# A change to a kernel

A Trainium2 kernel in raw Bass. Each change is traced through the code before it is run; then its result is given, and at the end why.

## The kernel

This version passes the check below. Parts that the changes do not touch are left out, as marked.

~~~python
from contextlib import ExitStack
import concourse.bass as bass
import numpy as np
from concourse import mybir
B = 1024
NF = 39
D = 32
K1 = 128
HALF = K1 // 2
K2 = 128
DC = 16
T1, T2 = 512, 256
P = 128
TILES = B // P
PAIRS = 4
GT = 512
GB = GT // D
QUAD = P // D
PARTS = 3
COPIES = P // NF
KX = COPIES * NF
HM = (NF + 1) // 2
IN_HALF = (HM, NF - HM)
GI = NF
GR = HALF + GI
GQ = 32
BLOCKS = [(0, 12, 0, 0, 0), (12, 24, 0, GQ, 0), (24, 36, 0, 2 * GQ, 0), (36, NF, 0, 3 * GQ, 0),
          (GQ, NF, GQ, 3 * GQ, NF - 36)]
GSLOTS = 12
NARR = 5
NPROD = 7
CH = 4
CHUNKS = D // CH
# ... lines 34 to 37 left out
I32 = mybir.dt.int32
ARRAYS_OF = [(0, 1), (1, 2), (1, 3), (0, 2), (2, 3), (0, 3), (0, 4)]
LAST_USE = [max(k for k, of in enumerate(ARRAYS_OF) if a in of) for a in range(NARR)]
# ... lines 41 to 45 left out
def rows_each(rows):
    each = -(-rows // P)
    return each if rows % each == 0 else None
def looked_up(table_rows):
    fits = [f for f, rows in enumerate(table_rows) if rows_each(rows) and rows_each(rows) <= LOOKUP_PARTS]
    return fits[-LOOKUPS:]
def pieces():
    out = [(a, c * NF, base[a], NF) for a in range(1, 4) for c, base in enumerate(BASE_SETS)]
    return out + [(4, 0, LEFT_STEP, NF), (4, NF, 0, NF)]
def plan_products():
    fields = [[r % NF for r in range(KX)]] + [[None] * KX for _ in range(1, NARR)]
    for a, row, field, rows in pieces():
        fields[a][row:row + rows] = [(field + r) % NF for r in range(rows)]
    pair = [[(i, j) for i, j in zip(fields[a], fields[b]) if j is not None] for a, b in ARRAYS_OF]
    assert len({(min(p), max(p)) for rows in pair for p in rows}) == sum(map(len, pair)) == NF * (NF + 1) // 2
    return pair
ROWS_OF = [len(rows) for rows in plan_products()]
def constants():
    part = {"ident": np.eye(P, dtype=np.float32)}
    for each in range(1, LOOKUP_PARTS + 1):
        part[f"row{each}"] = (np.arange(P)[:, None] * each + np.arange(each)).astype(np.float32)
    part["mask"] = np.repeat((np.arange(P)[:, None] // D == np.arange(QUAD)).astype(np.float32), GI, 1)
    return part
def columns_of(part):
    at, out = 0, {}
    for name, a in part.items():
# ... lines 72 to 102 stand in the diff
    lookups = looked_up(table_rows)
    with ExitStack() as ctx:
        def sb(name, shape, dt=F32):
            return ctx.enter_context(nc.sbuf_tensor(name, shape, dt))
        def bank(name):
            return ctx.enter_context(nc.psum_tensor(name, [P, 512], F32))
        def sem(name):
# ... lines 110 to 119 stand in the diff
        w_top3 = sb("w_top3", [P, T2 // P])
# ... lines 121 to 130 stand in the diff
        x_apart = sb("x_apart", [P, 2, 2 * QUAD, QUAD * GI])
        m_sum = sb("m_sum", [P, HM, P])
        g_sum = sb("g_sum", [P, GSLOTS, P])
        z2 = sb("z2", [P, P])
        z1_odd = sb("z1_odd", [HALF, P])
        z1_dense = sb("z1_dense", [HALF + DC, 2, P])
        h1 = sb("h1", [P, T1 // P, P])
        h2 = sb("h2", [P, T2 // P, P])
        y = sb("y", [1, 2, P])
        room = prod[:, :, :, :].rearrange("p s k n -> p (s k n)")
        places = [rows_each(table_rows[f]) * D for f in lookups]
        width = sum(places)
        def spread(of):
            return [of[0:table_rows[f] // rows_each(table_rows[f]), sum(places[:i]):sum(places[:i + 1])]
                    for i, f in enumerate(lookups)]
        tables = spread(room[:, 0:width])
        tables_rest = spread(room[:, width:2 * width])
        at = 2 * width
        table_parts = []
        for k in range(PARTS):
            table_parts.append(spread(room[:, at:at + width // 2].bitcast(BF16)))
            at += width // 2
        head_ids = room[:, at:at + len(lookups) * P]
# ... lines 154 to 159 stand in the diff
        turned = bank("turned")
        misc = bank("misc")
        gram = ctx.enter_context(nc.psum_tensor("gram", [P, 2, 512], F32))
        def cf(name):
            return const[:, cols[name][0]:cols[name][1]]
        s_ids = sem("s_ids")
        s_const = sem("s_const")
        s_wpair = sem("s_wpair")
        s_wlayer2 = sem("s_wlayer2")
        s_wtop = sem("s_wtop")
        s_dense = [sem("s_dense0"), sem("s_dense1")]
# ... lines 171 to 180 stand in the diff
        table_hi = sem("table_hi")
        table_rest = sem("table_rest")
        table_mid = sem("table_mid")
        table_lo = sem("table_lo")
        one_hot_ready = sem("one_hot_ready")
        lookup_done = sem("lookup_done")
# ... lines 187 to 192 stand in the diff
        h1_done = sem("h1_done")
        h1_ready = sem("h1_ready")
        h2_done = sem("h2_done")
# ... lines 196 to 204 stand in the diff
        htt_done = sem("htt_done")
        hx_hidden = sem("hx_hidden")
        xsel_done = sem("xsel_done")
        hx_fields = sem("hx_fields")
        apart_ready = sem("apart_ready")
# ... lines 210 to 219 stand in the diff
            sp.dma_start(ids[:, :, :], ap["ids"].rearrange("(t p) f -> p t f", p=P)).then_inc(s_ids, 16)
            sp.dma_start(head_ids_int[:, :], ap["head_ids"].partition_broadcast(P)).then_inc(s_head_ids, 16)
            sp.dma_start(const[:, :], ap["const"]).then_inc(s_const, 16)
            for i, f in enumerate(lookups):
# ... lines 224 to 233 stand in the diff
            sp.dma_start(w_top2[:, :, :], ap["W_top2"].rearrange("(k p) n -> p k n", p=P)).then_inc(s_wtop, 16)
# ... lines 235 to 344 stand in the diff
                for m in range(GSLOTS):
                    c = m % 2
# ... lines 347 to 381 stand in the diff
                pe.wait_ge(table_lo, i + 1)
                for c in range(each):
                    for k in range(PARTS):
                        last = nc.tensor.matmul(acc[:, i % 2, (i // 2) * D:(i // 2 + 1) * D],
                                                one_hot[i % 2][0:rows, c * P:(c + 1) * P],
                                                table_parts[k][i][:, c * D:(c + 1) * D],
                                                start=(c == 0 and k == 0), stop=(c == each - 1 and k == PARTS - 1))
# ... lines 389 to 524 stand in the diff
                act.wait_ge(table_rest, i + 1)
                nc.scalar.activation(table_parts[1][i], tables_rest[i], copy).then_inc(table_mid, 1)
            act.wait_ge(lookup_done, len(lookups))
# ... lines 528 to 586 stand in the diff
            nc.vector.memset(g_sum[:, :, :], 0.0).then_inc(zeroed, 1)
            nc.vector.memset(h2[:, 0, 0:1], 0.0).then_inc(xt_ready, 1)
            def match_ids(i):
                each = rows_each(table_rows[lookups[i]])
# ... lines 591 to 593 left out
                its = head_ids[0:rows, i * P:(i + 1) * P].rearrange("p (c b) -> p c b", c=1).to_broadcast([rows, each, P])
                row = cf(f"row{each}")[0:rows, :].rearrange("p (c b) -> p c b", b=1).to_broadcast([rows, each, P])
                nc.vector.tensor_tensor(one_hot[i % 2][0:rows, 0:each * P].rearrange("p (c b) -> p c b", c=each),
                                        its, row, ALU.is_equal).then_inc(one_hot_ready, 1)
            dve.wait_ge(s_const, 16)
            dve.wait_ge(head_ids_ready, 1)
            for i in range(len(lookups)):
                dve.wait_ge(table_hi, i + 1)
                nc.vector.tensor_tensor(tables_rest[i], tables[i], table_parts[0][i], ALU.subtract).then_inc(table_rest, 1)
                match_ids(i)
# ... lines 604 to 675 stand in the diff
    def rows(a):
        return np.asarray(a)
    lookups = looked_up([inputs[f"tbl_{f}"].shape[0] for f in range(NF)])
    w1 = rows(inputs["L0_rec_W1"]).reshape(NF, NF, K1)
    w_pair = np.zeros((P, NPROD, HALF), np.float32)
    w_pair_turned = np.zeros((P, NPROD, HALF), np.float32)
    for t, held in enumerate(plan_products()):
        for r, (i, j) in enumerate(held):
            w_pair[r, t] = w1[i, j, :HALF]
            if i != j:
                w_pair_turned[r, t] = w1[j, i, :HALF]
    w2 = rows(inputs["L0_rec_W2"]).reshape(NF, HALF, K2)
    w_layer2 = np.zeros((P, HM, K2), np.float32)
    for i in range(NF):
        par, m = i // HM, i % HM
        w_layer2[par * HALF:(par + 1) * HALF, m] = w2[i]
    w_final1 = np.zeros((P, GSLOTS, HALF), np.float32)
    w_final1_turned = np.zeros((P, GSLOTS, HALF), np.float32)
    for lo, hi, row, part, slot in BLOCKS:
        of = list(range(row, min(row + GQ, NF)))
        for c in range(lo, hi):
            w_final1[part:part + len(of), slot + c - lo] = w1[c, of, HALF:]
            if c >= GQ and row == 0:
                w_final1_turned[part:part + len(of), slot + c - lo] = w1[of, c, HALF:]
    arrays = {
        "ids": rows(inputs["ids"]),
        "head_ids": np.ascontiguousarray(rows(inputs["ids"])[:P, lookups].T).reshape(-1),
        "const": np.concatenate(list(constants().values()), 1),
        "w_pair": w_pair, "w_pair_turned": w_pair_turned, "w_layer2": w_layer2, "w_final1": w_final1,
        "w_final1_turned": w_final1_turned,
# ... lines 706 to 720 left out
~~~

## The check

Each version is built for the chip and then run in the instruction-level simulator with its race detector on. The run must end, and the outputs must be finite and agree with the reference within bounds. A version can fail by a data race, a semaphore race, a deadlock, NaN or inf, wrong values, a read of memory that it has not written, or a refusal by the build. The simulator fills memory that was never written with NaN and refuses most reads of bytes that still belong to an earlier tile.

## Change 1, to the kernel above

~~~diff
--- before.py
+++ after.py
@@ -72,31 +72,6 @@
         out[name] = (at, at + a.shape[1])
         at += a.shape[1]
     return out, at
-class Tile:
-    def __init__(self, eng, reg, mul, add, slot, known, first=False, last=False):
-        self.eng, self.reg, self.mul, self.add, self.known = eng, reg, mul, add, known
-        self.slot, self.first, self.last = slot, first, last
-        self.turn = None if last else PAIRS - 1 if first else PAIRS - 2
-    def linear(self, by, plus):
-        if self.reg is None:
-            return by * self.add + plus
-        key = (by * self.mul, by * self.add + plus)
-        if key not in self.known:
-            self.known[key] = self.eng.snap(self.reg * key[0] + key[1])
-        return self.known[key]
-    def pairs(self, q):
-        return self.linear(PAIRS, q)
-    def starts(self, q, back=1):
-        return self.first and q < back
-    def tiles(self, n):
-        return self.linear(1, n)
-def over_tiles(eng, body):
-    body(Tile(eng, None, 0, 0, 0, {}, first=True))
-    with eng.Fori(0, (TILES - 2) // 2) as it:
-        known = {}
-        body(Tile(eng, it, 2, 1, 1, known))
-        body(Tile(eng, it, 2, 2, 0, known))
-    body(Tile(eng, None, 0, TILES - 1, 1, {}, last=True))
 def build(nc, ap, out):
     cols, ncols = columns_of(constants())
     table_rows = [ap[f"tbl_{f}"].shape[0] for f in range(NF)]
@@ -110,10 +85,8 @@
             return ctx.enter_context(nc.semaphore(name))
         const = sb("const", [P, ncols])
         w_pair = sb("w_pair", [P, NPROD, HALF])
-        w_pair_turned = sb("w_pair_turned", [P, NPROD, HALF])
         w_layer2 = sb("w_layer2", [P, HM, K2])
         w_final1 = sb("w_final1", [P, GSLOTS, HALF])
-        w_final1_turned = sb("w_final1_turned", [P, GSLOTS, HALF])
         w_top1_z2 = sb("w_top1_z2", [P, T1])
         w_top1_z1 = sb("w_top1_z1", [HALF + DC, T1])
         w_top2 = sb("w_top2", [P, T1 // P, T2])
@@ -121,10 +94,9 @@
         b_top1 = sb("b_top1", [P, T1 // P])
         b_top2 = sb("b_top2", [P, T2 // P])
         ids = sb("ids", [P, TILES, NF], I32)
-        ids_now = sb("ids_now", [P, 2, NF], I32)
         x = sb("x", [P, 2, NF, D])
         xt = sb("xt", [KX, 2, P * D])
-        arrays = sb("arrays", [KX, NARR - 1, 2 * GT])
+        arrays = sb("arrays", [KX, 2, NARR - 1, 2 * GT])
         prod = sb("prod", [P, 2, NPROD, 2 * GT])
         hidden_t = sb("hidden_t", [P, GT])
         hx = sb("hx", [P, 2, 2 * QUAD, GR])
@@ -154,6 +126,10 @@
         at += len(lookups) * P
         one_hot = [room[:, at + i * LOOKUP_PARTS * P // 2:at + (i + 1) * LOOKUP_PARTS * P // 2].bitcast(BF16)
                    for i in range(2)]
+        early = arrays[:, :, :, :].rearrange("p s a n -> p (s a n)")
+        w_pair_turned = early[:, 0:NPROD * HALF].rearrange("p (k n) -> p k n", n=HALF)
+        w_final1_turned = m_sum[:, 0:GSLOTS * HALF // P, :].rearrange("p m b -> p (m b)")\
+                                                           .rearrange("p (k n) -> p k n", n=HALF)
         head_ids_int = sb("head_ids_int", [P, len(lookups) * P], I32)
         acc = ctx.enter_context(nc.psum_tensor("acc", [P, 2, 512], F32))
         fresh = [bank("fresh0"), bank("fresh1")]
@@ -171,10 +147,9 @@
         gathered = [sem("gathered0"), sem("gathered1")]
         head_gathered = sem("head_gathered")
         zeroed = sem("zeroed")
+        apart_zeroed = sem("apart_zeroed")
         w_ready = sem("w_ready")
         final1_ready = sem("final1_ready")
-        ids_copied = sem("ids_copied")
-        gather_go = sem("gather_go")
         s_head_ids = sem("s_head_ids")
         s_table = [sem(f"s_table{i}") for i in range(len(lookups))]
         head_ids_ready = sem("head_ids_ready")
@@ -187,6 +162,8 @@
         looked_up_kept = sem("looked_up_kept")
         xtr_done = sem("xtr_done")
         xt_ready = sem("xt_ready")
+        xt_copied = sem("xt_copied")
+        first_copied = sem("first_copied")
         z_done = sem("z_done")
         z2_ready = sem("z2_ready")
         z1_ready = sem("z1_ready")
@@ -196,9 +173,8 @@
         h2_ready = sem("h2_ready")
         y_done = sem("y_done")
         y_ready = sem("y_ready")
-        y_out = sem("y_out")
-        xt_copied = [sem(f"xt_copied{q}") for q in range(PAIRS)]
-        array_ready = [None] + [sem(f"array_ready{a}") for a in range(1, NARR)]
+        y_out = [sem("y_out0"), sem("y_out1")]
+        array_ready = [None] + [[sem(f"array_ready{a}_{s}") for s in range(2)] for a in range(1, NARR)]
         prod_ready = [sem(f"prod_ready{k}") for k in range(NPROD)]
         main_done = sem("main_done")
         hidden_ready = sem("hidden_ready")
@@ -210,10 +186,11 @@
         gram_done = [sem("gram_done_a"), sem("gram_done_b")]
         last_kept = sem("last_kept")
         sums_kept = [sem("sums_kept_a"), sem("sums_kept_b")]
-        def gather_count(n, t):
-            if n.reg is None:
-                return 16 * NF * ((n.add + t + 1) // 2)
-            return n.eng.snap(n.reg * (16 * NF) + 16 * NF * ((n.add + t + 1) // 2))
+        def copied(eng, t, q):
+            if t == q == 0:
+                eng.wait_ge(first_copied, 16 * (COPIES - 1))
+            else:
+                eng.wait_ge(xt_copied, 16 * (COPIES - 1) * (t + 1))
         block = ctx.enter_context(nc.Block())
         @block.sync
         def _(sp):
@@ -224,10 +201,10 @@
                 sp.dma_start(tables[i], ap[f"tbl_{f}"].rearrange("(p c) d -> p (c d)", c=rows_each(table_rows[f])))\
                   .then_inc(s_table[i], 16)
             sp.dma_start(w_pair[:, :, :], ap["w_pair"]).then_inc(s_wpair, 16)
-            sp.dma_start(w_pair_turned[:, :, :], ap["w_pair_turned"]).then_inc(s_wpair, 16)
+            sp.dma_start(w_pair_turned, ap["w_pair_turned"][0:KX]).then_inc(s_wpair, 16)
             sp.dma_start(w_layer2[:, :, :], ap["w_layer2"]).then_inc(s_wlayer2, 16)
             sp.dma_start(w_final1[:, :, :], ap["w_final1"]).then_inc(s_wlayer2, 16)
-            sp.dma_start(w_final1_turned[:, :, :], ap["w_final1_turned"]).then_inc(s_wlayer2, 16)
+            sp.dma_start(w_final1_turned, ap["w_final1_turned"]).then_inc(s_wlayer2, 16)
             sp.dma_start(w_top1_z1[0:HALF, :], ap["W_top1"][0:HALF, :]).then_inc(s_wtop, 16)
             sp.dma_start(w_top1_z2[:, :], ap["W_top1"][HALF:HALF + K2, :]).then_inc(s_wtop, 16)
             sp.dma_start(w_top1_z1[HALF:, :], ap["W_top1"][HALF + K2:, :]).then_inc(s_wtop, 16)
@@ -235,110 +212,92 @@
             sp.dma_start(w_top3[:, :], ap["W_top3"]).then_inc(s_wtop, 16)
             sp.dma_start(b_top1[:, :], ap["b_top1"]).then_inc(s_wtop, 16)
             sp.dma_start(b_top2[:, :], ap["b_top2"]).then_inc(s_wtop, 16)
-            both = 16 * (COPIES - 1)
-            def copy_fields(n, q):
-                tokens = slice(q * 2 * GT, (q + 1) * 2 * GT)
+            def build_arrays(t, q):
+                quarter = PAIRS * t + q
+                if q == 0 or quarter == 1:
+                    copied(sp, t, q)
+                if quarter == 0:
+                    sp.wait_ge(w_ready, 1)
+                for a, row, field, rows in pieces():
+                    if quarter >= 2:
+                        sp.wait_ge(prod_ready[LAST_USE[a]], 2 * (quarter - 1))
+                    sp.dma_start(arrays[row:row + rows, quarter % 2, a - 1, :],
+                                 xt[field:field + rows, t % 2, q * 2 * GT:(q + 1) * 2 * GT])\
+                      .then_inc(array_ready[a][quarter % 2], 16)
+            def copy_fields(t, lo, hi, done):
+                sp.wait_ge(xt_ready, CHUNKS * (t + 1) + 1)
                 for c in range(1, COPIES):
-                    sp.dma_start(xt[c * NF:(c + 1) * NF, n.slot, tokens], xt[0:NF, n.slot, tokens])\
-                      .then_inc(xt_copied[q], 16)
-            def build_arrays(n, q, ahead=True):
-                for i, (a, row, field, rows) in enumerate(pieces()):
-                    if i == 1 and q + 1 < PAIRS and ahead:
-                        sp.wait_ge(xt_copied[q + 1], n.linear(both, both))
-                    elif not n.starts(q):
-                        sp.wait_ge(prod_ready[LAST_USE[a]], n.pairs(q))
-                    sp.dma_start(arrays[row:row + rows, a - 1, :],
-                                 xt[field:field + rows, n.slot, q * 2 * GT:(q + 1) * 2 * GT]).then_inc(array_ready[a], 16)
-            def tile(n):
-                sp.wait_ge(xt_ready, n.linear(CHUNKS, CHUNKS + 1))
-                copy_fields(n, 0)
-                sp.wait_ge(xt_copied[0], n.linear(both, both))
-                if n.first:
-                    build_arrays(n, 0, ahead=False)
-                    copy_fields(n, 1)
-                    sp.wait_ge(xt_copied[1], both)
-                else:
-                    copy_fields(n, 1)
-                    build_arrays(n, 0)
-                copy_fields(n, 2)
-                copy_fields(n, 3)
-                for q in range(1, PAIRS):
-                    build_arrays(n, q)
-            over_tiles(sp, tile)
-            sp.wait_ge(y_out, 16 * TILES)
+                    sp.dma_start(xt[c * NF:(c + 1) * NF, t % 2, lo:hi], xt[0:NF, t % 2, lo:hi]).then_inc(done, 16)
+            copy_fields(0, 0, 2 * GT, first_copied)
+            copy_fields(0, 2 * GT, P * D, xt_copied)
+            for t in range(TILES):
+                for q in range(PAIRS):
+                    build_arrays(t, q)
+                    if q == 3 and t + 1 < TILES:
+                        copy_fields(t + 1, 0, P * D, xt_copied)
+            sp.wait_ge(y_out[0], 16 * TILES // 2)
+            sp.wait_ge(y_out[1], 16 * TILES // 2)
         @block.gpsimd
         def _(pool):
             pool.wait_ge(s_ids, 16)
-            def tile(n):
-                if not n.first:
-                    pool.wait_ge(xt_ready, n.linear(CHUNKS, 1 - CHUNKS))
-                pool.tensor_copy(ids_now[:, n.slot, :], ids[:, bass.ds(n.tiles(0), 1), :].rearrange("p a f -> p (a f)"))\
-                    .then_inc(ids_copied, 1)
-                pool.wait_ge(ids_copied, n.tiles(1))
-                pool.sem_inc(gather_go, 1)
+            for t in range(TILES):
+                if t >= 2:
+                    pool.wait_ge(xt_ready, CHUNKS * (t - 1) + 1)
                 for f in range(NF):
-                    if n.first and f in lookups:
+                    if t == 0 and f in lookups:
                         continue
-                    done = gathered[n.slot]
-                    if n.first:
+                    done = gathered[t % 2]
+                    if t == 0:
                         done = head_gathered
                     pool.indirect_dma_start(
-                        out=x[:, n.slot, f, :], out_offset=None, in_=ap[f"tbl_{f}"],
-                        in_offset=bass.IndirectOffsetOnAxis(ap=ids_now[:, n.slot, f:f + 1], axis=0),
+                        out=x[:, t % 2, f, :], out_offset=None, in_=ap[f"tbl_{f}"],
+                        in_offset=bass.IndirectOffsetOnAxis(ap=ids[:, t, f:f + 1], axis=0),
                     ).then_inc(done, 16)
-            over_tiles(pool, tile)
         @block.tensor
         def _(pe):
-            def transposes(n, t, c):
-                if n.reg is not None:
-                    nc.tensor.transpose(fresh[c % 2][:, 0:P], x[:, (n.slot + t) % 2, 0:P // D, :].rearrange("p f d -> p (f d)"),
-                                        cf("ident"))
+            def transposes(t, c):
                 for i in range(CH):
-                    last = nc.tensor.transpose(fresh[c % 2][0:NF, i * P:(i + 1) * P], x[:, (n.slot + t) % 2, :, c * CH + i],
-                                               cf("ident"))
+                    last = nc.tensor.transpose(fresh[c % 2][0:NF, i * P:(i + 1) * P], x[:, t % 2, :, c * CH + i], cf("ident"))
                 last.then_inc(xtr_done, 1)
-            def hidden(n, q, k):
-                if k == 0 and not n.starts(q, back=2):
-                    pe.wait_ge(hidden_ready, n.pairs(q - 1))
-                pe.wait_ge(prod_ready[k], n.pairs(q + 1))
+            def hidden(quarter, k):
+                if k == 0 and quarter >= 2:
+                    pe.wait_ge(hidden_ready, quarter - 1)
                 rows = ROWS_OF[k]
                 for g in range(2):
-                    last = nc.tensor.matmul(acc[g * HALF:(g + 1) * HALF, q % 2, :], w_pair[0:rows, k, :],
-                                            prod[0:rows, q % 2, k, g * GT:(g + 1) * GT],
+                    pe.wait_ge(prod_ready[k], 2 * quarter + g + 1)
+                    last = nc.tensor.matmul(acc[g * HALF:(g + 1) * HALF, quarter % 2, :], w_pair[0:rows, k, :],
+                                            prod[0:rows, quarter % 2, k, g * GT:(g + 1) * GT],
                                             start=(k == 0), stop=(k == NPROD - 1))
                 if k == NPROD - 1:
                     last.then_inc(main_done, 1)
-            def turn_hidden(n, q):
-                if not n.starts(q):
-                    pe.wait_ge(hx_fields, n.pairs(q + 1))
-                pe.wait_ge(hidden_ready, n.pairs(q + 1))
+            def turn_hidden(quarter):
+                if quarter + 1 < PAIRS * TILES or quarter >= 1:
+                    pe.wait_ge(hx_fields, quarter + 1)
+                pe.wait_ge(hidden_ready, quarter + 1)
                 for u in range(QUAD):
                     last = nc.tensor.transpose(turned[:, u * P:(u + 1) * P], hidden_t[:, u * P:(u + 1) * P], cf("ident"))
                 last.then_inc(htt_done, 1)
-            def turn_fields(n, q):
+            def turn_fields(t, q):
+                if PAIRS * t + q >= 1:
+                    pe.wait_ge(hx_hidden, PAIRS * t + q)
                 for u in range(2 * QUAD):
                     at = q * 2 * GT + (u % 2) * GT + (u // 2) * P
-                    last = nc.tensor.transpose(turned[:, u * GI:(u + 1) * GI], xt[0:NF, n.slot, at:at + P],
+                    last = nc.tensor.transpose(turned[:, u * GI:(u + 1) * GI], xt[0:NF, t % 2, at:at + P],
                                                cf("ident")[0:NF, 0:NF])
                 last.then_inc(xsel_done, 1)
-            def gram_sums(n, q, g, at_end=False):
-                pe.wait_ge(hx_hidden, n.pairs(q + 1))
-                pe.wait_ge(hx_fields, n.pairs(q + 1))
-                pe.wait_ge(apart_ready, n.pairs(q + 1))
-                sums = gram
-                if at_end and g == 0:
-                    sums = acc
-                elif at_end:
-                    pe.wait_ge(sums_kept[1], n.pairs(q))
-                elif g == 1 or not n.starts(q):
-                    pe.wait_ge(sums_kept[1 - g], n.pairs(q + g))
+            def gram_sums(quarter, g, sums=gram):
+                pe.wait_ge(hx_hidden, quarter + 1)
+                pe.wait_ge(hx_fields, quarter + 1)
+                pe.wait_ge(apart_ready, quarter + 1)
+                if sums is gram and (g == 1 or quarter >= 1):
+                    pe.wait_ge(sums_kept[1 - g], quarter + g)
                 for u in range(QUAD):
                     last = nc.tensor.matmul(sums[0:GR, u // 2, (u % 2) * QUAD * GI:(u % 2 + 1) * QUAD * GI],
-                                            hx[:, q % 2, 2 * u + g, :], x_apart[:, q % 2, 2 * u + g, :],
+                                            hx[:, quarter % 2, 2 * u + g, :], x_apart[:, quarter % 2, 2 * u + g, :],
                                             start=True, stop=True)
                 last.then_inc(gram_done[g], 1)
-            def layer2(n):
-                pe.wait_ge(sums_kept[1], n.pairs(0))
+            def layer2(t):
+                pe.wait_ge(sums_kept[1], PAIRS * (t + 1))
                 for m in range(HM):
                     nc.tensor.matmul(misc[:, 0:P], w_layer2[:, m, :], m_sum[:, m, :],
                                      start=(m == 0), stop=(m == HM - 1))
@@ -347,35 +306,30 @@
                     last = nc.tensor.matmul(misc[c * HALF:(c + 1) * HALF, P:2 * P], w_final1[:, m, :],
                                             g_sum[:, m, :], start=(m < 2), stop=(m >= GSLOTS - 2))
                 last.then_inc(z_done, 1)
-            def tower1(n):
-                slot = 1 - n.slot
-                pe.wait_ge(z2_ready, n.tiles(0))
-                pe.wait_ge(s_dense[slot], dense_loads(n))
+            def tower1(t):
+                pe.wait_ge(z2_ready, t + 1)
+                pe.wait_ge(s_dense[t % 2], 16 * (t // 2 + 1))
                 for c in range(T1 // P):
                     nc.tensor.matmul(misc[:, c * P:(c + 1) * P], w_top1_z2[:, c * P:(c + 1) * P], z2[:, :],
                                      start=True, stop=False)
                     if c == 0:
-                        pe.wait_ge(z1_ready, n.tiles(0))
+                        pe.wait_ge(z1_ready, t + 1)
                     last = nc.tensor.matmul(misc[:, c * P:(c + 1) * P], w_top1_z1[:, c * P:(c + 1) * P],
-                                            z1_dense[:, slot, :], start=False, stop=True)
+                                            z1_dense[:, t % 2, :], start=False, stop=True)
                 last.then_inc(h1_done, 1)
-            def tower2(n):
-                pe.wait_ge(h1_ready, n.tiles(0))
+            def tower2(t):
+                pe.wait_ge(h1_ready, t + 1)
                 for c in range(T2 // P):
                     for k in range(T1 // P):
                         last = nc.tensor.matmul(misc[:, c * P:(c + 1) * P], w_top2[:, k, c * P:(c + 1) * P], h1[:, k, :],
                                                 start=(k == 0), stop=(k == T1 // P - 1))
                 last.then_inc(h2_done, 1)
-            def tower3(n):
-                pe.wait_ge(h2_ready, n.tiles(0))
+            def tower3(t):
+                pe.wait_ge(h2_ready, t + 1)
                 for k in range(T2 // P):
                     last = nc.tensor.matmul(misc[0:1, 0:P], w_top3[:, k:k + 1], h2[:, k, :],
                                             start=(k == 0), stop=(k == T2 // P - 1))
                 last.then_inc(y_done, 1)
-            def dense_loads(n):
-                if n.reg is None:
-                    return 16 * ((n.add - 1) // 2 + 1)
-                return n.eng.snap(n.reg * 16 + 16 * ((n.add - 1) // 2 + 1))
             for i, f in enumerate(lookups):
                 rows, each = tables[i].shape[0], rows_each(table_rows[f])
                 pe.wait_ge(one_hot_ready, i + 1)
@@ -389,136 +343,143 @@
                 last.then_inc(lookup_done, 1)
             for _ in range(WARM_UP):
                 nc.tensor.matmul(fresh[0][:, 0:ncols], cf("ident"), const[:, :], start=True, stop=True)
-            first = Tile(pe, None, 0, 0, 0, {}, first=True)
             pe.wait_ge(looked_up_kept, len(lookups))
             pe.wait_ge(head_gathered, 16 * (NF - len(lookups)))
             for c in range(CHUNKS):
                 if c >= 2:
                     pe.wait_ge(xt_ready, c)
-                transposes(first, 0, c)
+                transposes(0, c)
             pe.wait_ge(w_ready, 1)
             pe.wait_ge(s_wlayer2, 3 * 16)
             pe.wait_ge(final1_ready, 1)
             pe.wait_ge(s_wtop, 7 * 16)
-            def pair(n, q):
-                tower = not n.first
-                def chunk(c):
-                    if n.turn and q == (n.turn if c >= CHUNKS // 2 else n.turn - 1):
-                        if c == 0:
-                            pe.wait_ge(gathered[1 - n.slot], gather_count(n, 1))
-                        pe.wait_ge(xt_ready, n.linear(CHUNKS, CHUNKS + c))
-                        transposes(n, 1, c)
-                chunk(4)
-                if not n.starts(q, back=2):
-                    gram_sums(n, q - 2, 1)
-                chunk(5)
-                if not n.starts(q):
-                    turn_hidden(n, q - 1)
-                hidden(n, q, 0)
-                chunk(6)
-                hidden(n, q, 1)
-                chunk(7)
-                if tower and q == 3:
-                    tower2(n)
-                hidden(n, q, 2)
-                if tower and q == 1:
-                    layer2(n)
-                if not n.starts(q):
-                    gram_sums(n, q - 1, 0)
-                turn_fields(n, q)
-                chunk(0)
-                hidden(n, q, 3)
-                chunk(1)
-                hidden(n, q, 4)
-                chunk(2)
-                hidden(n, q, 5)
-                if tower and q == 1:
-                    tower1(n)
-                if tower and q == 3:
-                    tower3(n)
-                chunk(3)
-                hidden(n, q, 6)
-            def tile(n):
+            def next_fields(t, c):
+                if c == 0:
+                    pe.wait_ge(gathered[(t + 1) % 2], 16 * NF * ((t + 1 + 1) // 2))
+                pe.wait_ge(xt_ready, CHUNKS * (t + 1) + c)
+                transposes(t + 1, c)
+            def quarter_of(t, q):
+                now = PAIRS * t + q
+                turn = t + 1 < TILES and q in (1, 2)
+                c = (q - 1) * CHUNKS // 2
+                if now >= 2:
+                    gram_sums(now - 2, 1)
+                if turn:
+                    next_fields(t, c)
+                    next_fields(t, c + 1)
+                hidden(now, 0)
+                hidden(now, 1)
+                if now >= 1:
+                    turn_hidden(now - 1)
+                if turn:
+                    next_fields(t, c + 2)
+                if t >= 1 and q == 3:
+                    tower2(t - 1)
+                hidden(now, 2)
+                hidden(now, 3)
+                if t >= 1 and q == 1:
+                    layer2(t - 1)
+                if t >= 1 and q == 2:
+                    tower1(t - 1)
+                if now >= 1:
+                    gram_sums(now - 1, 0)
+                turn_fields(t, q)
+                if turn:
+                    next_fields(t, c + 3)
+                hidden(now, 4)
+                hidden(now, 5)
+                hidden(now, 6)
+                if t >= 1 and q == 3:
+                    tower3(t - 1)
+            for t in range(TILES):
                 for q in range(PAIRS):
-                    pair(n, q)
-            over_tiles(pe, tile)
-            end = Tile(pe, None, 0, TILES, 0, {})
-            gram_sums(end, -2, 1)
-            turn_hidden(end, -1)
-            gram_sums(end, -1, 0, at_end=True)
+                    quarter_of(t, q)
+            end = PAIRS * TILES
+            gram_sums(end - 2, 1)
+            turn_hidden(end - 1)
+            gram_sums(end - 1, 0, acc)
             pe.wait_ge(last_kept, 1)
-            gram_sums(end, -1, 1, at_end=True)
+            gram_sums(end - 1, 1)
             pe.wait_ge(last_kept, 3)
-            layer2(end)
-            pe.wait_ge(z2_ready, end.tiles(0))
-            tower1(end)
-            tower2(end)
-            tower3(end)
+            layer2(TILES - 1)
+            tower1(TILES - 1)
+            tower2(TILES - 1)
+            tower3(TILES - 1)
         @block.scalar
         def _(act):
             copy = ACT.Copy
             act.wait_ge(s_head_ids, 16)
             nc.scalar.activation(head_ids, head_ids_int[:, :], copy).then_inc(head_ids_ready, 1)
-            def keep_transposes(n, t, c):
-                slot = (n.slot + t) % 2
-                act.wait_ge(xtr_done, n.linear(CHUNKS, CHUNKS * t + c + 1))
-                if c == 0 and not n.first:
-                    act.wait_ge(prod_ready[NPROD - 1], n.pairs(0))
-                    act.wait_ge(xsel_done, n.pairs(0))
-                at = xt[0:NF, slot, :].rearrange("p (b d) -> p b d", d=D)[:, :, c * CH:(c + 1) * CH]
+            def keep_transposes(t, c):
+                act.wait_ge(xtr_done, CHUNKS * t + c + 1)
+                if c == 0 and t >= 2:
+                    act.wait_ge(prod_ready[NPROD - 1], 2 * PAIRS * (t - 1))
+                    act.wait_ge(xsel_done, PAIRS * (t - 1))
+                at = xt[0:NF, t % 2, :].rearrange("p (b d) -> p b d", d=D)[:, :, c * CH:(c + 1) * CH]
                 nc.scalar.activation(at, fresh[c % 2][0:NF, :].rearrange("p (d b) -> p b d", d=CH), copy).then_inc(xt_ready, 1)
-            def keep_hidden(n, q):
-                act.wait_ge(main_done, n.pairs(q + 1))
-                nc.scalar.activation(hidden_t[:, :], acc[:, q % 2, :], copy).then_inc(hidden_ready, 1)
-            def keep_turned_hidden(n, q):
-                act.wait_ge(htt_done, n.pairs(q + 1))
-                nc.scalar.activation(hx[:, q % 2, :, 0:HALF], turned[:, :].rearrange("p (u j) -> p u j", j=HALF), copy)\
+            def keep_hidden(quarter):
+                act.wait_ge(main_done, quarter + 1)
+                if quarter >= 1:
+                    act.wait_ge(htt_done, quarter)
+                nc.scalar.activation(hidden_t[:, :], acc[:, quarter % 2, :], copy).then_inc(hidden_ready, 1)
+            def keep_turned_hidden(quarter):
+                act.wait_ge(htt_done, quarter + 1)
+                nc.scalar.activation(hx[:, quarter % 2, :, 0:HALF], turned[:, :].rearrange("p (u j) -> p u j", j=HALF), copy)\
                     .then_inc(hx_hidden, 1)
-            def keep_fields(n, q):
-                act.wait_ge(xsel_done, n.pairs(q + 1))
-                nc.scalar.activation(hx[:, q % 2, :, HALF:GR],
+            def keep_fields(quarter):
+                act.wait_ge(xsel_done, quarter + 1)
+                if quarter >= 2:
+                    act.wait_ge(gram_done[1], quarter - 1)
+                nc.scalar.activation(hx[:, quarter % 2, :, HALF:GR],
                                      turned[:, 0:2 * QUAD * GI].rearrange("p (u i) -> p u i", i=GI), copy)\
                     .then_inc(hx_fields, 1)
-            def keep_sums(n, q, g, blocks=BLOCKS, of=gram):
-                act.wait_ge(gram_done[g], n.pairs(q + 1))
-                src = of[:, :, 0:2 * QUAD * GI].rearrange("p h (b i) -> p h b i", i=GI)
-                at = (q % PAIRS) * 2 * GB + g * GB
+            def keep_sums(quarter, g, blocks=BLOCKS, of=gram):
+                act.wait_ge(gram_done[g], quarter + 1)
+                if quarter == 0 and g == 0:
+                    act.wait_ge(final1_ready, 1)
+                if quarter % PAIRS == 0 and g == 0 and quarter >= PAIRS:
+                    act.wait_ge(z_done, quarter // PAIRS)
+                src = of[:, :, 0:2 * QUAD * GI].rearrange("p h (b i) -> p i h b", i=GI)
+                at = (quarter % PAIRS) * 2 * GB + g * GB
                 for half, fields in enumerate(IN_HALF):
                     to = m_sum[half * HALF:(half + 1) * HALF, 0:fields, at:at + GB]
-                    last = nc.scalar.activation(to.rearrange("p m (h b) -> p h b m", h=2),
-                                                src[0:HALF, :, :, half * HM:half * HM + fields], copy)
+                    last = nc.scalar.activation(to.rearrange("p m (h b) -> p m h b", h=2),
+                                                src[0:HALF, half * HM:half * HM + fields, :, :], copy)
                 for lo, hi, row, part, slot in blocks:
                     rows = min(GQ, NF - row)
                     to = g_sum[part:part + rows, slot:slot + hi - lo, at:at + GB]
-                    last = nc.scalar.activation(to.rearrange("p m (h b) -> p h b m", h=2),
-                                                src[HALF + row:HALF + row + rows, :, :, lo:hi], copy)
+                    last = nc.scalar.activation(to.rearrange("p m (h b) -> p m h b", h=2),
+                                                src[HALF + row:HALF + row + rows, lo:hi, :, :], copy)
                 last.then_inc(sums_kept[g], 1)
-            def keep_z(n):
-                act.wait_ge(z_done, n.tiles(0))
+            def keep_z(t):
+                act.wait_ge(z_done, t + 1)
                 nc.scalar.activation(z1_odd[:, :], misc[HALF:P, P:2 * P], copy)
-                nc.scalar.activation(z1_dense[0:HALF, 1 - n.slot, :], misc[0:HALF, P:2 * P], copy)
+                nc.scalar.activation(z1_dense[0:HALF, t % 2, :], misc[0:HALF, P:2 * P], copy)
                 nc.scalar.activation(z2[:, :], misc[:, 0:P], copy).then_inc(z2_ready, 1)
-            def relu1(n):
-                act.wait_ge(h1_done, n.tiles(0))
+            def relu1(t):
+                act.wait_ge(h1_done, t + 1)
                 for c in range(T1 // P):
                     last = nc.scalar.activation(h1[:, c, :], misc[:, c * P:(c + 1) * P], ACT.Relu,
                                                 bias=b_top1[:, c:c + 1])
                 last.then_inc(h1_ready, 1)
-            def relu2(n):
-                act.wait_ge(h2_done, n.tiles(0))
+            def relu2(t):
+                act.wait_ge(h2_done, t + 1)
                 for c in range(T2 // P):
                     last = nc.scalar.activation(h2[:, c, :], misc[:, c * P:(c + 1) * P], ACT.Relu,
                                                 bias=b_top2[:, c:c + 1])
                 last.then_inc(h2_ready, 1)
-            def keep_y(n):
-                act.wait_ge(y_done, n.tiles(0))
-                nc.scalar.activation(y[0:1, 1 - n.slot, :], misc[0:1, 0:P], copy).then_inc(y_ready, 1)
-            def load_dense(n):
-                act.dma_start(z1_dense[HALF:, n.slot, :], ap["dense_t"][:, bass.ds(n.linear(P, 0), P)])\
-                   .then_inc(s_dense[n.slot], 16)
-            def store_y(n):
-                act.wait_ge(y_ready, n.tiles(0))
-                act.dma_start(out[:, bass.ds(n.linear(P, -P), P)], y[0:1, 1 - n.slot, :]).then_inc(y_out, 16)
+            def keep_y(t):
+                act.wait_ge(y_done, t + 1)
+                if t >= 2:
+                    act.wait_ge(y_out[t % 2], 16 * (t // 2))
+                nc.scalar.activation(y[0:1, t % 2, :], misc[0:1, 0:P], copy).then_inc(y_ready, 1)
+            def load_dense(t):
+                if t >= 2:
+                    act.wait_ge(h1_done, t - 1)
+                act.dma_start(z1_dense[HALF:, t % 2, :], ap["dense_t"][:, t * P:(t + 1) * P]).then_inc(s_dense[t % 2], 16)
+            def store_y(t):
+                act.wait_ge(y_ready, t + 1)
+                act.dma_start(out[:, t * P:(t + 1) * P], y[0:1, t % 2, :]).then_inc(y_out[t % 2], 16)
             for i in range(len(lookups)):
                 act.wait_ge(s_table[i], 16)
                 nc.scalar.activation(table_parts[0][i], tables[i], copy).then_inc(table_hi, 1)
@@ -528,59 +489,55 @@
             for i, f in enumerate(lookups):
                 nc.scalar.activation(x[:, 0, f, :], acc[:, i % 2, (i // 2) * D:(i // 2 + 1) * D], copy)\
                   .then_inc(looked_up_kept, 1)
-            first = Tile(act, None, 0, 0, 0, {}, first=True)
             act.wait_ge(zeroed, 2)
             for c in range(CHUNKS):
-                keep_transposes(first, 0, c)
+                keep_transposes(0, c)
             act.wait_ge(s_wtop, 7 * 16)
-            def pair(n, q):
-                tower = not n.first
-                def chunk(c):
-                    if n.turn and q == (n.turn if c >= CHUNKS // 2 else n.turn - 1):
-                        keep_transposes(n, 1, c)
+            def quarter_of(t, q):
+                now = PAIRS * t + q
+                turn = t + 1 < TILES and q in (1, 2)
+                c = (q - 1) * CHUNKS // 2
                 if q == 0:
-                    load_dense(n)
-                if not n.starts(q):
-                    keep_hidden(n, q - 1)
-                chunk(4)
-                chunk(5)
-                if not n.starts(q):
-                    keep_turned_hidden(n, q - 1)
-                if not n.starts(q, back=2):
-                    keep_sums(n, q - 2, 1)
-                chunk(6)
-                chunk(7)
-                if tower and q == 3:
-                    relu2(n)
-                if tower and q == 1:
-                    keep_z(n)
-                keep_fields(n, q)
-                chunk(0)
-                if not n.starts(q):
-                    keep_sums(n, q - 1, 0)
-                chunk(1)
-                chunk(2)
-                if tower and q == 1:
-                    relu1(n)
-                if tower and q == 3:
-                    keep_y(n)
-                    store_y(n)
-                chunk(3)
-            def tile(n):
+                    load_dense(t)
+                if now >= 1:
+                    keep_hidden(now - 1)
+                if turn:
+                    keep_transposes(t + 1, c)
+                    keep_transposes(t + 1, c + 1)
+                if now >= 2:
+                    keep_sums(now - 2, 1)
+                if now >= 1:
+                    keep_turned_hidden(now - 1)
+                if turn:
+                    keep_transposes(t + 1, c + 2)
+                if t >= 1 and q == 3:
+                    relu2(t - 1)
+                if t >= 1 and q == 1:
+                    keep_z(t - 1)
+                if t >= 1 and q == 2:
+                    relu1(t - 1)
+                keep_fields(now)
+                if turn:
+                    keep_transposes(t + 1, c + 3)
+                if now >= 1:
+                    keep_sums(now - 1, 0)
+                if t >= 1 and q == 3:
+                    keep_y(t - 1)
+                    store_y(t - 1)
+            for t in range(TILES):
                 for q in range(PAIRS):
-                    pair(n, q)
-            over_tiles(act, tile)
-            end = Tile(act, None, 0, TILES, 0, {})
-            keep_hidden(end, -1)
-            keep_turned_hidden(end, -1)
-            keep_sums(end, -2, 1, [])
-            keep_sums(end, -1, 0, [], acc)
-            keep_sums(end, -1, 1, [])
-            keep_z(end)
-            relu1(end)
-            relu2(end)
-            keep_y(end)
-            store_y(end)
+                    quarter_of(t, q)
+            end = PAIRS * TILES
+            keep_hidden(end - 1)
+            keep_turned_hidden(end - 1)
+            keep_sums(end - 2, 1, [])
+            keep_sums(end - 1, 0, [], acc)
+            keep_sums(end - 1, 1, [])
+            keep_z(TILES - 1)
+            relu1(TILES - 1)
+            relu2(TILES - 1)
+            keep_y(TILES - 1)
+            store_y(TILES - 1)
         @block.vector
         def _(dve):
             nc.vector.memset(m_sum[:, HM - 1, :], 0.0).then_inc(zeroed, 1)
@@ -604,72 +561,69 @@
                 dve.wait_ge(table_mid, i + 1)
                 nc.vector.tensor_tensor(table_parts[2][i], tables_rest[i], table_parts[1][i], ALU.subtract)\
                   .then_inc(table_lo, 1)
+            nc.vector.memset(x_apart[:, :, :, :], 0.0).then_inc(apart_zeroed, 1)
             dve.wait_ge(s_wpair, 2 * 16)
-            nc.vector.tensor_tensor(w_pair[:, :, :], w_pair[:, :, :], w_pair_turned[:, :, :], ALU.add).then_inc(w_ready, 1)
+            nc.vector.tensor_tensor(w_pair[0:KX, :, :], w_pair[0:KX, :, :], w_pair_turned, ALU.add).then_inc(w_ready, 1)
             dve.wait_ge(s_wlayer2, 3 * 16)
-            nc.vector.tensor_tensor(w_final1[:, :, :], w_final1[:, :, :], w_final1_turned[:, :, :], ALU.add)\
+            nc.vector.tensor_tensor(w_final1[:, :, :], w_final1[:, :, :], w_final1_turned, ALU.add)\
               .then_inc(final1_ready, 1)
-            def multiply(n, q, k0, k1):
-                tile_of, pair_of = divmod(q, PAIRS)
-                slot = (n.slot + tile_of) % 2
-                both = 16 * (COPIES - 1)
-                dve.wait_ge(xt_copied[pair_of], n.linear(both, both * (tile_of + 1)))
-                if not n.starts(q, back=2):
-                    dve.wait_ge(main_done, n.pairs(q - 1))
+            def multiply(quarter, k0, k1):
+                t, q = divmod(quarter, PAIRS)
+                copied(dve, t, q)
+                if quarter >= 2:
+                    dve.wait_ge(main_done, quarter - 1)
                 for k in range(k0, k1):
                     rows = ROWS_OF[k]
                     operands = []
                     for of in ARRAYS_OF[k]:
                         if of:
                             loads = 16 * len([p for p in pieces() if p[0] == of])
-                            dve.wait_ge(array_ready[of], n.linear(PAIRS * loads, (q + 1) * loads))
-                            operands.append(arrays[0:rows, of - 1, :])
+                            dve.wait_ge(array_ready[of][quarter % 2], loads * (quarter // 2 + 1))
+                            operands.append(arrays[0:rows, quarter % 2, of - 1, :])
                         else:
-                            operands.append(xt[0:rows, slot, pair_of * 2 * GT:(pair_of + 1) * 2 * GT])
-                    nc.vector.tensor_tensor(prod[0:rows, q % 2, k, :], *operands, ALU.mult).then_inc(prod_ready[k], 1)
-            def set_apart(n, q):
-                dve.wait_ge(hx_fields, n.pairs(q + 1))
-                src = hx[:, q % 2, :, HALF:GR]
-                mask = cf("mask").rearrange("p (b i) -> p b i", i=GI)
+                            operands.append(xt[0:rows, t % 2, q * 2 * GT:(q + 1) * 2 * GT])
+                    for g in range(2):
+                        lo, hi = g * GT, (g + 1) * GT
+                        nc.vector.tensor_tensor(prod[0:rows, quarter % 2, k, lo:hi], operands[0][:, lo:hi],
+                                                operands[1][:, lo:hi], ALU.mult).then_inc(prod_ready[k], 1)
+            def set_apart(quarter):
+                dve.wait_ge(hx_fields, quarter + 1)
+                if quarter >= 2:
+                    dve.wait_ge(gram_done[1], quarter - 1)
                 for b in range(QUAD):
-                    last = nc.vector.tensor_tensor(
-                        x_apart[:, q % 2, :, b * GI:(b + 1) * GI], src,
-                        mask[:, b:b + 1, :].to_broadcast([P, 2 * QUAD, GI]), ALU.mult)
+                    last = nc.vector.tensor_copy(
+                        x_apart[b * D:(b + 1) * D, quarter % 2, :, b * GI:(b + 1) * GI],
+                        hx[b * D:(b + 1) * D, quarter % 2, :, HALF:GR])
                 last.then_inc(apart_ready, 1)
-            def add_z1(n):
-                dve.wait_ge(z2_ready, n.tiles(0))
-                z1 = z1_dense[0:HALF, 1 - n.slot, :]
-                nc.vector.tensor_tensor(z1, z1, z1_odd[:, :], ALU.add)\
-                  .then_inc(z1_ready, 1)
-            multiply(Tile(dve, None, 0, 0, 0, {}, first=True), 0, 0, NPROD)
-            def pair(n, q):
-                more = not (n.last and q == PAIRS - 1)
-                if q == PAIRS - 1:
-                    set_apart(n, q)
+            def add_z1(t):
+                dve.wait_ge(z2_ready, t + 1)
+                z1 = z1_dense[0:HALF, t % 2, :]
+                nc.vector.tensor_tensor(z1, z1, z1_odd[:, :], ALU.add).then_inc(z1_ready, 1)
+            dve.wait_ge(apart_zeroed, 1)
+            multiply(0, 0, NPROD)
+            for t in range(TILES):
+                for q in range(PAIRS):
+                    now = PAIRS * t + q
+                    more = now + 1 < PAIRS * TILES
+                    if more and q != PAIRS - 1:
+                        multiply(now + 1, 0, 5)
+                    set_apart(now)
+                    if t >= 1 and q == 1:
+                        add_z1(t - 1)
                     if more:
-                        multiply(n, q + 1, 0, NPROD)
-                else:
-                    multiply(n, q + 1, 0, 5)
-                    if not n.first and q == 1:
-                        add_z1(n)
-                    set_apart(n, q)
-                    multiply(n, q + 1, 5, NPROD)
-            def tile(n):
-                for q in range(PAIRS):
-                    pair(n, q)
-            over_tiles(dve, tile)
-            end = Tile(dve, None, 0, TILES, 0, {})
-            for q, g, of in ((-2, 1, gram), (-1, 0, acc), (-1, 1, gram)):
-                dve.wait_ge(gram_done[g], end.pairs(q + 1))
-                src = of[:, :, 0:2 * QUAD * GI].rearrange("p h (b i) -> p h b i", i=GI)
-                at = (q % PAIRS) * 2 * GB + g * GB
+                        multiply(now + 1, 0 if q == PAIRS - 1 else 5, NPROD)
+            end = PAIRS * TILES
+            for quarter, g, of in ((end - 2, 1, gram), (end - 1, 0, acc), (end - 1, 1, gram)):
+                dve.wait_ge(gram_done[g], quarter + 1)
+                src = of[:, :, 0:2 * QUAD * GI].rearrange("p h (b i) -> p i h b", i=GI)
+                at = (quarter % PAIRS) * 2 * GB + g * GB
                 for lo, hi, row, part, slot in BLOCKS:
                     rows = min(GQ, NF - row)
                     to = g_sum[part:part + rows, slot:slot + hi - lo, at:at + GB]
-                    last = nc.vector.tensor_copy(to.rearrange("p m (h b) -> p h b m", h=2),
-                                                 src[HALF + row:HALF + row + rows, :, :, lo:hi])
+                    last = nc.vector.tensor_copy(to.rearrange("p m (h b) -> p m h b", h=2),
+                                                 src[HALF + row:HALF + row + rows, lo:hi, :, :])
                 last.then_inc(last_kept, 1)
-            add_z1(end)
+            add_z1(TILES - 1)
 def kernel(**inputs):
     import concourse.bacc as bacc
     from concourse.bass_utils import run_bass_kernel_spmd
~~~

### Trace

1. Hunks in order.
- `Tile` and `over_tiles` go; loops become Python loops over `t`, `q`, with `quarter = 4t+q`.
- `w_pair_turned`, `w_final1_turned`, `ids_now` lose their tensors; `arrays` gains a slot dimension; the two turned weights become views of `arrays` and `m_sum`.
- Semaphores: `apart_zeroed`, `first_copied`, single `xt_copied`, two `y_out`, `array_ready[a][slot]`; `ids_copied`, `gather_go` go.
- SP: new `build_arrays`, `copy_fields`. Pool: gathers index `ids` directly.
- PE: waits renumbered, per-half `prod_ready`, new order. ACT: new order and waits, `keep_sums` view `p i h b`.
- DVE: `x_apart` memset, halved products, `set_apart` by quadrant copies, tail view `p i h b`.

2. Space. `arrays` grows 16384 B; 1792+3072+312 B leave, net 11208 B. Bytes: w_pair 1792, w_layer2 10240, w_final1 3072, top weights and biases about 8224, ids 1248, x 9984, xt 32768, arrays 32768, prod 57344, hidden_t 2048, hx 6592, x_apart 9984, m_sum 10240, g_sum 6144, z2, z1_odd and z1_dense 2048, h1, h2 and y 4096. That is 198592 B. `const` is at most 2048 B, since `fresh[0][:, 0:ncols]` is one bank; `head_ids_int` is 512 B per lookup. The Trainium skill's SBUF page gives about 208 KiB (212992 B) usable. About 12,200 B remain, for about 23 lookups, and `acc` has two banks of D-wide columns. The number of lookups is in an omitted line; the `prod` overlay also has to hold all their tables. No overflow is shown.

3. Does the `w_pair_turned` view collide? It is columns 0:448 of slot 0, array 1, over KX=117 partitions; source `[0:KX]` and sum `w_pair[0:KX]` match, and matmuls read at most 117 rows. The first array write there is quarter 0, behind `sp.wait_ge(w_ready, 1)`. Quarter 1 writes slot 1, at column 4096 on. Closed.

4. `w_final1_turned` takes `m_sum[:, 0:6, :]`, 768 elements = 12*64. The early memset touches only index 19. The first `m_sum` write is `keep_sums(0,0)`, behind `act.wait_ge(final1_ready, 1)`, after the DVE read. The count `3*16` on `s_wlayer2` still holds. Closed.

5. xt copies. COPIES=3, so each copy set adds 32. Quarter 0 uses `first_copied` 32 for columns 0:1024; quarter 1 waits `xt_copied` 32 for the rest. Tile 1's copies are issued after SP has itself passed `xt_copied` 32, so no later increment can fill an earlier count; tile 7 waits 256 likewise. Copy of tile t+1 waits `xt_ready` 8(t+2)+1, the whole tile plus the DVE one.

6. Can arrays be overwritten early? Quarter 2 waits `prod_ready[LAST_USE[a]]` >= 2: both halves of quarter 0. Quarter 31 waits 60 = products through 29. LAST_USE is 2, 4, 5, 6 for arrays 1 to 4, and DVE issues k ascending. `array_ready[a][slot]` counts 48 (32 for a=4) per use; DVE waits `loads*(quarter//2+1)`, and the next same-slot load follows that use. No mixed increments.

7. xt reuse: tile 2 chunk 0 waits `prod_ready[6]` >= 8 and `xsel_done` >= 4, exactly tile 0's four quarters; DMA reads of xt precede those products through `array_ready`. Tile 7 waits 48 and 24. Closed.

8. Gathers. t=2 waits `xt_ready` 9, so every transpose of tile 0 has been consumed. `gathered[1]` needs 624 for t+1=1, `gathered[0]` 624 for tile 2, `gathered[1]` 1248 for tile 3. Lookup fields in tile 0 come through `looked_up_kept`. `ids[:, t, f:f+1]` is covered by `s_ids`. Index buffers are never rewritten now.

9. Fresh banks: chunk c of tile t+1 waits 8(t+1)+c, that is chunk c-2 kept. q=1 does 0..3, q=2 does 4..7, the same on ACT. The removed full-height transpose fed no read, as only rows 0:39 are read and the transposes behind it rewrite those.

10. `turned` is shared. In quarter 5 PE does `turn_hidden(4)` after `hx_fields` 5, then `turn_fields(5)` after `hx_hidden` 5. Each waits for the previous contents to be copied. `hidden_t` is rewritten only after `htt_done`. `acc` slot and `prod` slot use `hidden_ready` quarter-1 and `main_done` quarter-1.

11. Is there a cycle? Quarter 5 (t=1,q=1), PE: gram(3,1) needs `sums_kept[0]` 4, given at the end of ACT quarter 4; chunks 0, 1; hidden 0, 1; `turn_hidden(4)`; chunk 2; hidden 2, 3; `layer2(0)` needs `sums_kept[1]` 4; gram(4,0); fields; chunk 3. ACT: hidden(4), chunks 0, 1, sums(3,1), turned(4), chunk 2, `keep_z(0)`, fields(5), chunk 3, sums(4,0). Each ACT need precedes PE's next dependence on it. DVE gives products 0..4 of quarter 5 before `set_apart(4)`; but at iteration 3 (q=3) `set_apart(3)` comes first and needs fields(3) and `gram_done[1]` 2. In quarter 6, `tower1(0)` needs `z1_ready`, issued in DVE iteration 5 after `hx_fields` 6. No cycle. SP's quarter 7 loads need products of quarter 5, then tile 2's copies need the chunks of quarter 6, also without one.

12. Can m_sum or g_sum be overwritten before layer2? `keep_sums(4,0)` waits `z_done` 1, and ACT has already passed `keep_z(0)`. `misc` passes layer2, keep_z, tower1, relu1, tower2, relu2, tower3, keep_y; the next layer2 waits a `sums_kept` that follows keep_y on ACT.

13. `x_apart`: DVE memsets both slots, waits `apart_zeroed`, then each quadrant b copies partitions 32b..32b+31 to columns b*39. That equals the old mask product, and the off-blocks stay zero. Reuse waits `gram_done[1]` quarter-1. `hx` fields have the same wait; hidden columns follow `keep_sums(quarter-2,1)` on ACT. One tensor input means the VectorE page's two-input hang condition does not start here.

14. `keep_sums` view: input [i, h, b] against output [m, h, b], h=2, b=8, GB=16; the pairs match with three free dimensions.

15. Tail. `gram_sums(31,0,acc)` follows `hidden_ready` 32. `gram_sums(31,1)` waits `last_kept` 1 and `sums_kept[0]` 32. ACT and DVE read one bank together, ACT rows 0..63, DVE rows 64..102. The Trainium skill's PSUM page says different quadrants of a bank do not collide. `layer2(7)` waits `sums_kept[1]` 32 and `last_kept` 3.

16. Dense and y: `load_dense(t)` waits `h1_done` t-1, tower1(t-2) finished; `s_dense` counts 16 per slot use. `keep_y(2)` waits `y_out[0]` 16; the end waits 64 each, four stores per slot.

17. Room overlay: `multiply(0)` waits `first_copied`, which follows all xt chunks, `looked_up_kept` and `lookup_done`; every table and one-hot read is behind it.

18. No fault was found. The riskiest new access is the quarter 0 array load over `w_pair_turned`, closed by `sp.wait_ge(w_ready, 1)`; next is `m_sum` over the turned final weights, closed by the `final1_ready` wait. The forecast is a pass, with the residual risk in an ordering missed among the renumbered waits.

Verdict before the run: it passes the check (chance of passing: 85 in 100).

### Result

The version passed the check. It also gave the right result on a Trainium2 chip.

## Why change 1 passed

A near version failed with a semaphore race:

~~~text
SemaphoreRace: SP (I-85) waits for semaphore $135 xt_copied >= 32, which can be met by SP (I-78) (incremented it to 16), SP (I-79) (incremented it to 32) and also by SP (I-81) (incremented it to 48), SP (I-82) (incremented it to 64): on hardware the wait may pass after either.
~~~

From that version to this one (the hunks that bear on the fault; 9 others are left out):

~~~diff
--- before.py
+++ after.py
@@ -163,4 +164,5 @@
         xt_ready = sem("xt_ready")
         xt_copied = sem("xt_copied")
+        first_copied = sem("first_copied")
         z_done = sem("z_done")
         z2_ready = sem("z2_ready")
@@ -185,7 +187,9 @@
         last_kept = sem("last_kept")
         sums_kept = [sem("sums_kept_a"), sem("sums_kept_b")]
-        def copies_by(t, q):
-            each = 16 * (COPIES - 1)
-            return each if t == q == 0 else each * (t + 2)
+        def copied(eng, t, q):
+            if t == q == 0:
+                eng.wait_ge(first_copied, 16 * (COPIES - 1))
+            else:
+                eng.wait_ge(xt_copied, 16 * (COPIES - 1) * (t + 1))
         block = ctx.enter_context(nc.Block())
         @block.sync
@@ -212,26 +216,26 @@
                 quarter = PAIRS * t + q
                 if q == 0 or quarter == 1:
-                    sp.wait_ge(xt_copied, copies_by(t, q))
+                    copied(sp, t, q)
                 if quarter == 0:
                     sp.wait_ge(w_ready, 1)
-                    sp.wait_ge(final1_ready, 1)
                 for a, row, field, rows in pieces():
                     if quarter >= 2:
-                        sp.wait_ge(prod_ready[LAST_USE[a]], quarter - 1)
+                        sp.wait_ge(prod_ready[LAST_USE[a]], 2 * (quarter - 1))
                     sp.dma_start(arrays[row:row + rows, quarter % 2, a - 1, :],
                                  xt[field:field + rows, t % 2, q * 2 * GT:(q + 1) * 2 * GT])\
                       .then_inc(array_ready[a][quarter % 2], 16)
-            def copy_fields(t, lo, hi):
+            def copy_fields(t, lo, hi, done):
                 sp.wait_ge(xt_ready, CHUNKS * (t + 1) + 1)
                 for c in range(1, COPIES):
-                    sp.dma_start(xt[c * NF:(c + 1) * NF, t % 2, lo:hi], xt[0:NF, t % 2, lo:hi]).then_inc(xt_copied, 16)
-            copy_fields(0, 0, 2 * GT)
-            copy_fields(0, 2 * GT, P * D)
+                    sp.dma_start(xt[c * NF:(c + 1) * NF, t % 2, lo:hi], xt[0:NF, t % 2, lo:hi]).then_inc(done, 16)
+            copy_fields(0, 0, 2 * GT, first_copied)
+            copy_fields(0, 2 * GT, P * D, xt_copied)
             for t in range(TILES):
                 for q in range(PAIRS):
                     build_arrays(t, q)
-                    if q == 2 and t + 1 < TILES:
-                        copy_fields(t + 1, 0, P * D)
-            sp.wait_ge(y_out, 16 * TILES)
+                    if q == 3 and t + 1 < TILES:
+                        copy_fields(t + 1, 0, P * D, xt_copied)
+            sp.wait_ge(y_out[0], 16 * TILES // 2)
+            sp.wait_ge(y_out[1], 16 * TILES // 2)
         @block.gpsimd
         def _(pool):
@@ -560,9 +566,9 @@
             nc.vector.tensor_tensor(w_pair[0:KX, :, :], w_pair[0:KX, :, :], w_pair_turned, ALU.add).then_inc(w_ready, 1)
             dve.wait_ge(s_wlayer2, 3 * 16)
-            nc.vector.tensor_tensor(w_final1[0:KX, :, :], w_final1[0:KX, :, :], w_final1_turned, ALU.add)\
+            nc.vector.tensor_tensor(w_final1[:, :, :], w_final1[:, :, :], w_final1_turned, ALU.add)\
               .then_inc(final1_ready, 1)
             def multiply(quarter, k0, k1):
                 t, q = divmod(quarter, PAIRS)
-                dve.wait_ge(xt_copied, copies_by(t, q))
+                copied(dve, t, q)
                 if quarter >= 2:
                     dve.wait_ge(main_done, quarter - 1)
~~~

The easiest place to break is the start of tile 0. SP issues two copy sets back to back, both behind the same `xt_ready` count of 9, and then needs only the first for quarter 0. Each set has two DMAs of 16.

In the near version both sets raised `xt_copied`, and SP's first wait on it was for 32. The message names that wait, and says the increments to 16 and 32 or those to 48 and 64 can meet it. The Trainium skill's DMA page states the rule: DMAs in flight that share a semaphore can fill each other's count, so 32 need not mean that the first set landed.

Here `copy_fields(0, 0, 2 * GT, first_copied)` gives the first set its own semaphore, and `copied` sends SP and DVE to it when `t == q == 0`. The second set alone brings `xt_copied` to 32. Tile 1's copies raise it next, but SP issues them only after its own quarter 1 wait for 32 has passed. Later tiles repeat this: SP waits for 32(t+1) at `q == 0`, before it issues tile t+1's copies at `q == 3`. Tile 7 waits for 256. So no later copy is in flight when an earlier count is still open.

The trace in hindsight. The forecast was right. Step 5 decided it: quarter 0 on `first_copied` 32, quarter 1 on `xt_copied` 32, and later copies issued only after SP has passed that count. Steps 3 and 4, on the turned weights laid over `arrays` and `m_sum`, and step 11, on a cycle, were argued from the code; the simulator pass and the correct chip result agree with them. Step 2 left the number of lookups and the overlay's size open, since those lines are left out; the accepted build settles that the space sufficed.

To carry over. When a change splits a DMA transfer so that a consumer can start on its first part, check that the first part has its own semaphore, or that the first count is waited for before the second part is issued.
